# A change to a kernel

A Trainium2 kernel in raw Bass. Each change is traced through the code before it is run; then its result is given, and at the end why.

## The inputs

From the reference program:

~~~python
kernel_name = 'mk_early_fusion_d2_tok_img1024_r4_ea69bc'
~~~

The reference program's inputs, by name, type and shape:

~~~text
x: float32 [16, 3, 96, 96]
txt: float32 [16, 128, 256]
L0_tok_W: float32 [256, 768]
L0_tok_b: float32 [256]
L0_tok_cls_token: float32 [1, 1, 256]
L0_tok_pos_embedding: float32 [1, 37, 256]
L0_attn_W_attn: float32 [256, 768]
L0_attn_b_attn: float32 [768]
L0_attn_W_proj: float32 [256, 256]
L0_attn_b_proj: float32 [256]
L0_ffn_U1: float32 [256, 64]
L0_ffn_V1: float32 [64, 1024]
L0_ffn_b1: float32 [1024]
L0_ffn_U2: float32 [1024, 64]
L0_ffn_V2: float32 [64, 256]
L0_ffn_b2: float32 [256]
L1_attn_qn_w: float32 [256]
L1_attn_qn_b: float32 [256]
L1_attn_q_w: float32 [256, 256]
L1_attn_q_b: float32 [256]
L1_attn_kvn_w: float32 [256]
L1_attn_kvn_b: float32 [256]
L1_attn_kv_w: float32 [256, 512]
L1_attn_kv_b: float32 [512]
L1_attn_out_w: float32 [256, 256]
L1_attn_out_b: float32 [256]
L1_attn_ln_w: float32 [16]
L1_attn_ln_b: float32 [16]
L1_attn_rh_w: float32 [256, 1]
L1_attn_rh_b: float32 [1]
L1_ffn_gate_w: float32 [256, 8]
L1_ffn_w1: float32 [8, 256, 512]
L1_ffn_w2: float32 [8, 512, 256]
~~~

## The kernel

This version passes the check below. Parts that the changes do not touch are left out, as marked.

~~~python
from contextlib import ExitStack
import concourse.bass as bass
from concourse import mybir
F32 = mybir.dt.float32
F16 = mybir.dt.float16
BF16 = mybir.dt.bfloat16
I32 = mybir.dt.int32
U32 = mybir.dt.uint32
ALU = mybir.AluOpType
ACT = mybir.ActivationFunctionType
AX = mybir.AxisListType
B, T, D = 16, 165, 256
NP, TXT = 36, 128
R = (84, 81)
O = (0, 84)
H, HD = 16, 16
G = 4
NG = H // G
KD = D // 128
# ... lines 20 to 22 left out
PB = 2
# ... lines 24 to 38 left out
    link(nc.vector.scalar_tensor_tensor(out=tmp, in0=y, scalar=-0.5, in1=y, op0=ALU.mult, op1=ALU.mult))
    link(nc.vector.tensor_tensor(tmp, tmp, x, ALU.mult))
    link(nc.vector.scalar_tensor_tensor(out=y, in0=tmp, scalar=1.5, in1=y, op0=ALU.add, op1=ALU.mult))
def rsqrt(nc, link, y, yi, tmp, x):
    rsqrt_guess(nc, link, yi, x)
    for _ in range(3):
        rsqrt_step(nc, link, y, tmp, x)
class Chain:
    def __init__(self, eng, sem, per=0):
        self.eng, self.sem, self.per, self.k, self.turn = eng, sem, per, 0, 0
    def start(self, turn):
        assert not self.per or self.k in (0, self.per), self.k
        self.turn, self.k = turn, 0
    def count(self, ins):
        self.k += 1
        ins.then_inc(self.sem, 1)
    def __call__(self, ins):
        self.count(ins)
        self.hold()
    def hold(self):
        self.eng.wait_ge(self.sem, self.turn * self.per + self.k)
def build_program(nc, a, out):
    with ExitStack() as ctx:
        def sb(name, shape, dt=F32, to=ctx):
            return to.enter_context(nc.sbuf_tensor(name, shape, dt))
# ... lines 64 to 76 left out
        two = (ps_qk, ps_v)
        h = sb("h", [128, 2 * B, D])
        bst = sb("bst", [128, 2 * B, 6])
# ... lines 80 to 85 left out
        ident = sb("ident", [128, 128])
        ident16 = sb("ident16", [128, 128], F16)
        identb = sb("identb", [128, 128], BF16)
        selh = sb("selh", [128, H, R[0]], BF16)
        mask_s = sb("mask_s", [R[0], 2, T], BF16)
        mask_t = sb("mask_t", [128, 2, T], BF16)
        w_qkv = [sb(f"w_qkv{l}", [128, KD, 3 * D + l]) for l in range(2)]
        b_qkv = [sb(f"b_qkv{l}", [R[0], 3 * D]) for l in range(2)]
        w_out = [sb(f"w_out{l}", [128, KD, D]) for l in range(2)]
        b_out = [sb(f"b_out{l}", [128, D], BF16) for l in range(2)]
        ones_b = sb("ones_b", [128, 128], BF16)
        tri = sb("tri", [128, 128], BF16)
        cos_t = [sb(f"cos_t{l}", [R[0], 2, HD]) for l in range(2)]
        sin_t = [sb(f"sin_t{l}", [R[0], 2, HD]) for l in range(2)]
        nrm_w = sb("nrm_w", [128, KD, 2])
        nrm_b = sb("nrm_b", [128, KD, 2])
        nrm_bb = sb("nrm_bb", [128, KD, 2, R[0]])
        ln_w = sb("ln_w", [R[0], HD])
        ln_b = sb("ln_b", [R[0], HD])
        rh_b = sb("rh_b", [R[0], 1])
        u1 = sb("u1", [128, KD, RANK])
# ... lines 107 to 109 left out
        gate = sb("gate", [128, KD, NE])
# ... lines 111 to 119 left out
        loads = {n: sem(f"loaded_{n}") for n in ("embed", "txt", "consts", "attn0", "ffn0", "attn1", "moe")}
        moved = sem("moved")
        st_set = sem("st_set")
# ... lines 123 to 125 left out
        with ExitStack() as e:
            patches = sb("patches", [128, PK, B * NP], to=e)
            w_tok = sb("w_tok", [128, PK, D], to=e)
            pos2 = sb("pos2", [PB * NP, D], to=e)
            tokb = sb("tokb", [PB * NP, D], to=e)
            cls0 = sb("cls0", [1, D], to=e)
            pos0 = sb("pos0", [1, D], to=e)
            stage = sb("stage", [PB * NP, B // PB, D], to=e)
# ... lines 134 to 137 left out
            tri_f = sb("tri_f", [128, 128], to=e)
            selh_f = sb("selh_f", [128, H, R[0]], to=e)
            mask_sf = sb("mask_sf", [R[0], 2, T], to=e)
            mask_tf = sb("mask_tf", [128, 2, T], to=e)
            bias3 = [[sb(f"bias{l}{i}", [1, D], to=e) for i in range(2)] for l in range(2)]
            bias_p = [[sb(f"bias_p{l}{i}", [1, D], BF16, to=e) for i in range(3)] for l in range(2)]
            bias_s = sem("bias_s", e)
            bias_l = sem("bias_l", e)
            bias_z = sem("bias_z", e)
            bias_m = sem("bias_m", e)
            bias_mm = sem("bias_mm", e)
            bb_set = sem("bb_set", e)
            bias_done = sem("bias_done", e)
            with nc.Block() as block:
                @block.sync
                def _(sp):
                    L = loads["embed"]
                    sp.dma_start(patches[:, 0:3, :], a["patches"][:, 0:3, :]).then_inc(L, 16)
                    sp.dma_start(w_tok[:, :, :], a["w_tok"]).then_inc(L, 16)
                    sp.dma_start(patches[:, 3:6, :], a["patches"][:, 3:6, :]).then_inc(L, 16)
                    for i in range(PB):
                        sp.dma_start(pos2[NP * i:NP * i + NP, :], a["pos"][1:NP + 1, :]).then_inc(L, 16)
                    sp.dma_start(tokb[:, :], a["tok_b"].partition_broadcast(PB * NP)).then_inc(L, 16)
                    sp.dma_start(cls0[:, :], a["cls"]).then_inc(L, 16)
                    sp.dma_start(pos0[:, :], a["pos"][0:1, :]).then_inc(L, 16)
                    for l in range(2):
                        sp.dma_start(bias3[l][0][:, :], a[f"b_out{l}"]).then_inc(bias_s, 16)
                    L = loads["txt"]
                    n0 = R[0] - NP - 1
                    sp.dma_start(h[NP + 1:R[0], 0:2 * B:2, :], a["txt"][:, 0:n0, :].rearrange("b t d -> t b d")).then_inc(L, 16)
                    sp.dma_start(h[0:R[1], 1:2 * B:2, :], a["txt"][:, n0:TXT, :].rearrange("b t d -> t b d")).then_inc(L, 16)
                    for j in range(B // PB):
                        sp.wait_ge(emb_out, j + 1)
                        for i in range(PB):
                            sp.dma_start(h[1:NP + 1, 2 * (PB * j + i), :], stage[NP * i:NP * i + NP, j, :]).then_inc(moved, 16)
                    sp.wait_ge(bias_l, 10)
                    sp.wait_ge(bias_z, 2)
                    for l in range(2):
                        for i in range(3):
                            sp.dma_start(b_out[l][i:i + 1, :], bias_p[l][i][:, :]).then_inc(bias_m, 16)
                    sp.wait_ge(bias_m, 16 * 6)
                @block.scalar
                def _(act):
                    L = loads["attn0"]
                    act.dma_start(w_qkv[0][:, :, :], a["w_qkv0"]).then_inc(L, 16)
                    act.dma_start(b_qkv[0][:, :], a["b_qkv0"].partition_broadcast(R[0])).then_inc(L, 16)
                    act.dma_start(w_out[0][:, :, :], a["w_out0"]).then_inc(L, 16)
                    L = loads["consts"]
                    for t, n in ((ident, "ident"), (ident16, "ident16"),
                                 (selh_f, "selh"), (tri_f, "tri"), (valid, "valid"), (token_1, "token_1"), (spare_1, "spare_1"), (mask_sf, "mask_s"), (mask_tf, "mask_t"), (cos_t[0], "cos0"),
                                 (sin_t[0], "sin0"), (cos_t[1], "cos1"), (sin_t[1], "sin1")):
                        act.dma_start(t[:], a[n]).then_inc(L, 16)
                    for t, n in ((iota, "iota"), (block_no, "block_no"), (lane_no, "lane_no")):
                        act.dma_start(t[:, :], a[n].partition_broadcast(128)).then_inc(L, 16)
                    L = loads["attn1"]
                    act.dma_start(w_qkv[1][:, :, :], a["w_qkv1"]).then_inc(L, 16)
                    act.dma_start(b_qkv[1][:, :], a["b_qkv1"].partition_broadcast(R[0])).then_inc(L, 16)
                    act.dma_start(w_out[1][:, :, :], a["w_out1"]).then_inc(L, 16)
                    act.dma_start(nrm_w[:, :, :], a["nrm_w"]).then_inc(L, 16)
                    act.dma_start(nrm_b[:, :, :], a["nrm_b"]).then_inc(L, 16)
                    act.dma_start(ln_w[:, :], a["ln_w"].partition_broadcast(R[0])).then_inc(L, 16)
                    act.dma_start(ln_b[:, :], a["ln_b"].partition_broadcast(R[0])).then_inc(L, 16)
                    act.dma_start(rh_b[:, :], a["rh_b"].partition_broadcast(R[0])).then_inc(L, 16)
                    L = loads["ffn0"]
                    act.dma_start(u1[:, :, :], a["u1"]).then_inc(L, 16)
                    act.dma_start(v1[:, :], a["v1"]).then_inc(L, 16)
# ... lines 204 to 209 stand in the diff
                    for j in range(B // PB):
                        if j >= 2:
                            pe.wait_ge(emb_out, j - 1)
                        for k in range(PK):
                            mm = nc.tensor.matmul(ring[j % 2][0:PB * NP, 0, :],
                                                  patches[:, k, PB * NP * j:PB * NP * (j + 1)], w_tok[:, k, :],
                                                  start=(k == 0), stop=(k == PK - 1))
                        mm.then_inc(emb_mm, 1)
                    pe.wait_ge(bb_set, 4)
                    pe.wait_ge(loads["attn1"], 16 * 8)
                    for col, n, which in ((0, D, 0), (D, D, 1), (2 * D, D, 1)):
                        o = (ps_qk if col < 512 else ps_v)[0:R[0], col % 512:col % 512 + n]
                        for k in range(KD):
                            mm = nc.tensor.matmul(o, nrm_bb[:, k, which, :], w_qkv[1][:, k, col:col + n],
                                                  start=(k == 0), stop=(k == KD - 1))
                    mm.then_inc(bias_mm, 1)
                @block.vector
                def _(dve):
                    nc.vector.memset(zeros[:, :], 0.0).then_inc(zeros_set, 1)
                    nc.vector.memset(bst[:, :, :], 1.0).then_inc(st_set, 1)
                    dve.wait_ge(loads["embed"], 16 * 8)
                    nc.vector.tensor_tensor(cls0[:, :], cls0[:, :], pos0[:, :], ALU.add).then_inc(emb_add, 1)
                    nc.vector.tensor_tensor(pos2[:, :], pos2[:, :], tokb[:, :], ALU.add).then_inc(emb_add, 1)
# ... lines 233 to 273 stand in the diff
            link(nc.vector.tensor_tensor(vtmp[:, cols], vtmp[:, cols], vtmp[:, cols], ALU.mult))
            link(nc.vector.tensor_tensor(var[:, cols], bst[:, cols, 2], bst[:, cols, 5], ALU.add))
            link(nc.vector.tensor_scalar(vtmp[:, cols], vtmp[:, cols], 0.25, None, ALU.mult))
            link(nc.vector.scalar_tensor_tensor(out=var[:, cols], in0=var[:, cols], scalar=1.0 / D, in1=vtmp[:, cols], op0=ALU.mult, op1=ALU.add))
            link(nc.vector.tensor_scalar(mean[:, cols], mean[:, cols], 0.5, None, ALU.mult))
            link(nc.vector.tensor_scalar(vtmp[:, cols], var[:, cols], EPS, None, ALU.add))
            rsqrt(nc, link, rs[:, cols], rs[:, cols].bitcast(I32), vtmp2[:, cols], vtmp[:, cols])
            if second:
                link(nc.vector.tensor_tensor(vtmp2[:, cols], rs[:, cols], rs[:, cols], ALU.mult))
                link(nc.vector.tensor_tensor(vtmp2[:, cols], vtmp2[:, cols], var[:, cols], ALU.mult))
                link(nc.vector.tensor_scalar(vtmp2[:, cols], vtmp2[:, cols], EPS, None, ALU.add))
                rsqrt(nc, link, vtmp[:, cols], vtmp[:, cols].bitcast(I32), ratio[:, cols], vtmp2[:, cols])
                link(nc.vector.tensor_tensor(rs[:, cols], rs[:, cols], vtmp[:, cols], ALU.mult))
                link(nc.vector.tensor_tensor(ratio[:, cols], vtmp[:, cols], vtmp2[:, cols], ALU.mult))
        def tile_norms(dve, link, g):
            t0, t1 = HALVES[g]
            dve.wait_ge(hm_loaded[g], 16 * (g + 1))
            for t in range(t0, t1):
                nc.vector.bn_stats(bst[:, t, :], hm[:, t, :]).then_inc(tile_stats, 1)
            dve.wait_ge(tile_stats, t1)
            row_norms(dve, link, cols=slice(t0, t1))
        def row_stats(dve, b, resid_done):
            for c in range(2):
                dve.wait_ge(st_set, 1)
                dve.wait_ge(resid_done, b * 2 + c + 1)
                nc.vector.bn_stats(bst[0:R[c], bass.ds(b * 2 + c, 1), :].squeeze(1), h[0:R[c], bass.ds(b * 2 + c, 1), :].squeeze(1))
        def normed(b, c, xhat, done):
            r, t = R[c], 2 * b + c
            nc.vector.tensor_scalar(xhat[0:r, c, :], h[0:r, bass.ds(t, 1), :],
                                    mean[0:r, bass.ds(t, 1)], rs[0:r, bass.ds(t, 1)], ALU.subtract, ALU.mult).then_inc(done, 1)
        def attention(layer):
            causal = layer == 0
            with ExitStack() as e:
                def s_(name):
                    return sem(f"{name}_{layer}", e)
                def t_(name, shape, dt=F32):
                    return sb(f"{name}_{layer}", shape, dt, e)
# ... lines 311 to 313 left out
                xT = two_of("xT", [128, KD, T])
                qk = t_("qk", [R[0], 2, 2 * H, HD])
                ru = two_of("ru", [R[0], 2, 2 * H, HD])
                rw = t_("rw", [R[0], 2, 2 * H, HD])
                hl = t_("hl", [R[0], 2, 2 * H, 4, HD], F16)
                v_row = two_of("v_row", [R[0], 2, D])
                vaug = two_of("vaug", [R[0], 2, H, 32])
                kst = two_of("kst", [128, H // 2, 166], F16)
                qA = two_of("qA", [128, H // 2, 166], F16)
                qB = two_of("qB", [128, H // 2, 166], F16)
                mx = t_("mx", [R[0], 2, H])
                nm = t_("nm", [R[0], 2, H], BF16)
                nmT = two_of("nmT", [128, T], BF16)
# ... lines 327 to 329 left out
                y = t_("y", [R[0], 2, H, HD])
                yT = t_("yT", [128, KD, T])
                if layer == 1:
                    per = two_of("per", [R[0], 2])
# ... lines 334 to 337 left out
                    hx = t_("hx", [R[0], 2, 2 * H])
# ... lines 339 to 342 left out
                chain_s = s_("chain") if layer == 1 else None
                set_ok, ones_ok = s_("buffers_set"), s_("ones_set")
# ... lines 345 to 348 left out
                if layer == 1:
# ... lines 350 to 365 left out
                def q_of(hd, p):
                    return (qA, qB)[hd % 2][p]
                def key_cols(c):
                    return R[0] if causal and c == 0 else T
                def first_q(c):
                    return O[c] if causal else 0
                def run(eng, turn):
                    for t in range(-4, 3):
                        turn(t, t % 2, lambda k, t=t: 0 <= t + k < B)
                    n = (B - 7) // 2
# ... lines 376 to 378 left out
                    for t in range(2 * n + 3, B + 1):
                        turn(t, t % 2, lambda k, t=t: 0 <= t + k < B)
                with nc.Block() as block:
                    @block.sync
                    def _(sp):
                        if causal:
                            sp.wait_ge(zeros_set, 1)
                            sp.dma_start(h_rows[NTOK:NTOK + BK, :], zeros[:, :]).then_inc(spare_cleared, 16)
                            return
                        def send(b, sent):
                            sp.wait_ge(resid_done, b * 2 + 2)
                            for c in range(2):
                                sp.dma_start(h_rows[0:NTOK, :].rearrange("(b t) d -> t b d", t=T)[O[c]:O[c] + R[c], bass.ds(b, 1), :],
                                             h[0:R[c], bass.ds(b * 2 + c, 1), :]).then_inc(sent, 16)
                        done = -(-128 * HALVES[0][1] // T)
                        with sp.Fori(0, done) as i:
                            send(i, rows_sent[0])
                        sp.wait_ge(rows_sent[0], 16 * 2 * done)
                        t0, t1 = HALVES[0]
                        sp.dma_start(hm[:, t0:t1, :], h_rows[0:128 * t1, :].rearrange("(t p) d -> p t d", p=128)).then_inc(hm_loaded[0], 16)
                        with sp.Fori(done, B) as i:
                            send(i, rows_sent[1])
                        sp.wait_ge(rows_sent[1], 16 * 2 * (B - done))
                        sp.wait_ge(hm_set, 1)
                        t0, t1 = HALVES[1]
                        sp.dma_start(hm[:, t0:t1 - 1, :], h_rows[128 * t0:128 * (t1 - 1), :].rearrange("(t p) d -> p t d", p=128)).then_inc(hm_loaded[1], 16)
                        sp.dma_start(hm[0:rows_of(NT - 1), NT - 1, :], h_rows[128 * (NT - 1):NTOK, :]).then_inc(hm_loaded[1], 16)
                    @block.vector
                    def _(dve):
                        link = Chain(dve, start_l)
# ... lines 409 to 429 stand in the diff
                        start, link = link, Chain(dve, chain_s, 17 if layer == 1 else 0)
                        def xhats(b, p):
                            wait(dve, xhatT_done, b * 1)
                            for c in range(2):
                                normed(b, c, xhat, xhat_ready)
                        def qk_in(b, c):
                            r = R[c]
                            dve.wait_ge(qk_done, b * 2 + c + 1)
                            wait(dve, roped, b * 2)
                            nc.vector.tensor_tensor(qk[0:r, c, :, :].rearrange("r h d -> r (h d)"), ps_qk[0:r, :],
                                                    b_qkv[layer][0:r, 0:512], ALU.add).then_inc(qk_read, 1)
                        def v_in(b, p, c):
# ... lines 442 to 444 left out
                            nc.vector.tensor_tensor(v_row[p][0:r, c, :], ps_v[0:r, 0:D], b_qkv[layer][0:r, 512:768], ALU.add).then_inc(v_read, 1)
                            if layer == 1:
                                nc.vector.tensor_tensor(per[p][0:r, c:c + 1], ps_v[0:r, D:D + 1], ratio[0:r, bass.ds(b * 2 + c, 1)],
                                                        ALU.mult).then_inc(per_ready, 1)
                        def q_in(b, p, c):
                            r = R[c]
                            dve.wait_ge(qT_done, b * 2 + c + 1)
                            nc.vector.tensor_copy(qA[p][0:64, :, O[c]:O[c] + r], stacked(v16, 0, 64, r)).then_inc(qa_ready, 1)
                        def head_means(b, p):
# ... lines 454 to 457 left out
                            for c in range(2):
                                r = R[c]
                                dve.wait_ge(summed, b * 2 + c + 1)
                                nc.vector.tensor_scalar(hs2[0:r, c, :], hs1[0:r, c, :], -1.0 / HD, None, ALU.mult).then_inc(mean_ready, 1)
# ... lines 462 to 466 left out
                        def radii(b, p):
                            link.start(b)
                            dve.wait_ge(per_ready, b * 2 + 2)
                            link(nc.vector.tensor_scalar(per[p][:, :], per[p][:, :], rh_b[:, 0:1], 0.01, ALU.add, ALU.mult))
                            link(nc.vector.tensor_scalar(per[p][:, :], per[p][:, :], 0.5, 2.0, ALU.max, ALU.min))
                            link(nc.vector.tensor_tensor(rad2[:, :], per[p][:, :], per[p][:, :], ALU.mult))
                        def variances(b, p):
                            for c in range(2):
                                r = R[c]
                                dve.wait_ge(sq_summed, b * 2 + c + 1)
                                link.count(nc.vector.tensor_scalar(hx[0:r, c, :], hsq[p][0:r, c, :], rad2[0:r, c:c + 1], 1.0 / HD, ALU.mult, ALU.mult))
                            link.hold()
                            link(nc.vector.tensor_scalar(hv[:, :, :], hx[:, :, :], EPS, None, ALU.add))
# ... lines 480 to 482 left out
                        def scale_heads(b, p):
                            for c in range(2):
                                r = R[c]
                                nc.vector.tensor_scalar(hz[0:r, c, :], hy[0:r, c, :], per[p][0:r, c:c + 1], None, ALU.mult).then_inc(scale_ready, 1)
                            for c in range(2):
                                r = R[c]
                                dve.wait_ge(scale_ready, b * 2 + c + 1)
                                nc.vector.tensor_tensor(ru[p][0:r, c, :, :], ru[p][0:r, c, :, :],
                                                        hz[0:r, c, :].unsqueeze(2).to_broadcast([r, 2 * H, HD]), ALU.mult).then_inc(scaled, 1)
                        def lows(b, p):
                            for c in range(2):
                                r = R[c]
                                dve.wait_ge(hi_ready, b * 2 + c + 1)
                                nc.vector.tensor_tensor(hl[0:r, c, :, 1, :], ru[p][0:r, c, :, :], hl[0:r, c, :, 0, :],
                                                        ALU.subtract).then_inc(lo_ready, 1)
# ... lines 498 to 505 left out
                        def max_rows(b):
                            dve.wait_ge(max_done, b * 8 + 8)
                            for c in range(2):
                                nc.vector.tensor_scalar(nm[0:R[c], c, :], mx[0:R[c], c, :], -1.0, None, ALU.mult).then_inc(nm_ready, 1)
                        def maxima_in(b):
                            dve.wait_ge(nmT_done, b * 1 + 1)
                            wait(dve, st_ready, b * 8)
                            for p in range(2 if causal else 1):
                                nc.vector.tensor_copy(nmT[p][0:H, :], ob16[0:H, 0:T]).then_inc(nmT_ready, 1)
                        def normalize(b, c):
# ... lines 516 to 518 left out
                            nc.vector.reciprocal(den[0:r, c, :], o[:, :, HD:HD + 1].squeeze(2)).then_inc(den_ready, 1)
                            dve.wait_ge(den_ready, b * 2 + c + 1)
                            nc.vector.tensor_tensor(y[0:r, c, :, :], o[:, :, 0:HD],
                                                    den[0:r, c, :].unsqueeze(2).to_broadcast([r, H, HD]), ALU.mult).then_inc(y_ready, 1)
# ... lines 523 to 528 left out
                        def turn(s, p, on):
# ... lines 530 to 535 left out
                            if on(2) and layer == 1:
# ... lines 537 to 541 left out
                            for i in range(8):
# ... lines 543 to 546 left out
                                if on(2) and layer == 1:
# ... lines 548 to 560 left out
                                if on(2) and causal and i == 4:
                                    lows(s + 2, p)
                                if on(3) and layer == 1 and i == 6:
                                    head_means(s + 3, 1 - p)
                            if on(1):
                                max_rows(s + 1)
                            if on(2) and not causal:
                                lows(s + 2, p)
                            if on(-1) and causal:
                                row_stats(dve, s - 1, resid_done)
                            if layer == 1 and not on(2) and not on(1) and on(0):
                                tile_norms(dve, start, 0)
# ... lines 573 to 578 stand in the diff
                            cs = cos_t[layer][0:r, c, :].unsqueeze(1).to_broadcast([r, 2 * H, HD])
                            pool.wait_ge(qk_read, b * 2 + c + 1)
                            wait(pool, lo_ready, b * 2 - 2)
                            nc.gpsimd.tensor_tensor(ru[p][0:r, c, :, :], qk[0:r, c, :, :], cs, ALU.mult).then_inc(rope_parts, 1)
                            if layer == 1:
                                wait(pool, sq_summed, b * 2)
                            for half in range(2):
                                o = slice(8 * half, 8 * half + 8)
                                i = slice(8 - 8 * half, 16 - 8 * half)
                                sn = sin_t[layer][0:r, c, o].unsqueeze(1).to_broadcast([r, 2 * H, 8])
                                nc.gpsimd.tensor_tensor(rw[0:r, c, :, o], qk[0:r, c, :, i], sn, ALU.mult).then_inc(rope_parts, 1)
                            pool.wait_ge(rope_parts, b * 6 + 3 * c + 3)
                            nc.gpsimd.tensor_tensor(ru[p][0:r, c, :, :], ru[p][0:r, c, :, :], rw[0:r, c, :, :], ALU.add).then_inc(roped, 1)
                        def centre(b, p):
                            for c in range(2):
                                r = R[c]
                                pool.wait_ge(mean_ready, b * 2 + c + 1)
                                nc.gpsimd.tensor_tensor(ru[p][0:r, c, :, :], ru[p][0:r, c, :, :],
                                                        hs2[0:r, c, :].unsqueeze(2).to_broadcast([r, 2 * H, HD]), ALU.add).then_inc(centred, 1)
                        def weigh_heads(b, p):
                            for c in range(2):
                                r = R[c]
                                pool.wait_ge(scaled, b * 2 + c + 1)
                                nc.gpsimd.tensor_tensor(ru[p][0:r, c, :, :], ru[p][0:r, c, :, :],
                                                        ln_w[0:r, :].unsqueeze(1).to_broadcast([r, 2 * H, HD]), ALU.mult).then_inc(weighted, 1)
                                pool.wait_ge(weighted, b * 2 + c + 1)
                                nc.gpsimd.tensor_tensor(ru[p][0:r, c, :, :], ru[p][0:r, c, :, :],
                                                        ln_b[0:r, :].unsqueeze(1).to_broadcast([r, 2 * H, HD]), ALU.add).then_inc(shifted, 1)
                        def turn(s, p, on):
# ... lines 608 to 610 left out
                            if on(2) and layer == 1:
                                weigh_heads(s + 2, p)
                            if on(3) and layer == 1:
                                centre(s + 3, 1 - p)
                        run(pool, turn)
                    @block.scalar
                    def _(act):
                        act.wait_ge(set_ok, 11 if layer == 1 else 8)
                        def v_keep(b, p, c):
# ... lines 620 to 622 left out
                            nc.scalar.copy(vaug[p][0:r, c, :, 0:HD], v_row[p][0:r, c, :].rearrange("r (h d) -> r h d", h=H)).then_inc(v_kept, 1)
                        def k_in(b, p, c):
                            r = R[c]
                            act.wait_ge(kT_done, b * 2 + c + 1)
                            nc.scalar.copy(kst[p][:, :, O[c]:O[c] + r], stacked(t16, r=r)).then_inc(k_ready, 1)
                            act.wait_ge(qT_done, b * 2 + c + 1)
                            nc.scalar.copy(qB[p][64:128, :, O[c]:O[c] + r], stacked(v16, 64, 128, r)).then_inc(qb_ready, 1)
                        def exps(b, m):
# ... lines 631 to 634 left out
                            nc.scalar.activation(prob[g % 2][c][0:r, :, q0:T], st_tile[0:r, :, q0:T], ACT.Exp,
                                                 scale=HD ** -0.5).then_inc(exp_done, 1)
                        def out_in(b, p, g):
                            act.wait_ge(pv_done, b * 4 + g + 1)
                            nc.scalar.copy(oT[p][:, g, :], ps_o[:, 0:T]).then_inc(oT_ready, 1)
# ... lines 640 to 643 left out
                        def highs(b, p, c):
                            r = R[c]
                            if layer == 1:
# ... lines 647 to 650 left out
                            nc.scalar.copy(hl[0:r, c, :, 0, :], ru[p][0:r, c, :, :]).then_inc(hi_ready, 1)
                        def turn_in(done, b, dst, ready):
                            act.wait_ge(done, b * 1 + 1)
                            nc.scalar.copy(dst[:, :, :], ps_t[:, 0:336].rearrange("p (k t) -> p k t", k=KD)[:, :, 0:T]).then_inc(ready, 1)
                        def turn(s, p, on):
# ... lines 656 to 663 left out
                            for i in range(8):
# ... lines 665 to 673 left out
                                if on(2) and i in ((2, 3) if causal else (6, 7)):
                                    highs(s + 2, p, i - (2 if causal else 6))
                            if on(0):
                                out_in(s, p, NG - 1)
                            if on(3) and layer == 1:
# ... lines 679 to 681 left out
                    @block.tensor
                    def _(pe):
                        pe.wait_ge(loads["consts"], 16 * 16)
                        pe.wait_ge(loads["attn0"], 48)
                        pe.wait_ge(set_ok, 11 if layer == 1 else 8)
                        pe.wait_ge(ones_ok, 4 if causal else 2)
# ... lines 688 to 712 left out
                        def stacks(b, c):
                            r = R[c]
                            if c == 0:
                                wait(pe, xT_ready, min(b + 3, B) if isinstance(b, int) else b + 3)
                                wait(pe, resid_done, b * 2 - 4)
                                wait(pe, v_taken, min(b * 2 + 4, 2 * B) if isinstance(b, int) else b * 2 + 4)
# ... lines 719 to 752 left out
                        def scores_T(b, p, m):
                            g, c = divmod(m, 2)
                            r, q0 = R[c], first_q(c)
                            if m == 0:
                                pe.wait_ge(nmT_ready, b * (2 if causal else 1) + (2 if causal else 1))
# ... lines 758 to 782 left out
                        def project(b, c):
# ... lines 784 to 788 left out
                            nc.tensor.matmul(two[c][0:r, 0:D], ones_b[:, 0:r], b_out[layer][:, :], start=False, stop=True).then_inc(proj_done, 1)
# ... lines 790 to 837 left out
        def feed_forward():
            with ExitStack() as e:
# ... lines 840 to 844 left out
                start_l, set_ok = sem("start_l_f", e), sem("set_ok_f", e)
# ... lines 846 to 855 left out
                with nc.Block() as block:
                    @block.vector
                    def _(dve):
                        nc.vector.memset(pT[RANK:RANK + 1, :], 1.0).then_inc(set_ok, 1)
                        nc.vector.memset(qT[RANK:RANK + 1, :], 1.0).then_inc(set_ok, 1)
                        row_norms(dve, Chain(dve, start_l))
                        def turn(s, on):
# ... lines 863 to 872 left out
                            if on(2):
                                wait(dve, p_done, s + 2)
                                dve.wait_ge(xhatT_done, s + 3)
                                nc.vector.tensor_copy(xT[:, :, :], ps_t[:, 0:336].rearrange("p (k t) -> p k t", k=KD)[:, :, 0:T]).then_inc(xT_ready, 1)
# ... lines 877 to 888 left out
                    def _(act):
                        def turn(s, on):
                            if on(0):
                                for i in range(2):
                                    wait(act, q_done, s * 1)
                                    act.wait_ge(h_done, s * 2 + i + 1)
                                    nc.scalar.activation(hT[i][:, :, :], ring[i][:, :, 0:T], ACT.Gelu_apprx_tanh).then_inc(gelu_done, 1)
                        run(act, turn)
                    @block.tensor
                    def _(pe):
                        pe.wait_ge(loads["ffn0"], 16 * 5)
                        pe.wait_ge(set_ok, 2)
# ... lines 901 to 938 left out
        def route(lane_row, lane_add, lane_weight, block_expert, w1, w2):
            with ExitStack() as e:
# ... lines 941 to 952 left out
                before = sb("before", [1, NBK, NE], to=e)
# ... lines 954 to 971 left out
                with nc.Block() as block:
                    @block.sync
                    def _(sp):
                        for x in range(NE):
                            sp.dma_start(w1[:, x, :, :], a["w1"][:, x, :, :]).then_inc(loads["moe"], 16)
                            sp.dma_start(w2[:, x, :, :], a["w2"][:, x, :, :]).then_inc(loads["moe"], 16)
                        sp.wait_ge(xhat_ready, NT)
                        full = NTOK // 128
                        sp.dma_start(x_rows[0:128 * full, :].rearrange("(t p) d -> p t d", p=128), xr[:, 0:full, :]).then_inc(rows_written, 16)
                        sp.dma_start(x_rows[128 * full:NTOK, :], xr[0:NTOK - 128 * full, full, :]).then_inc(rows_written, 16)
                        sp.wait_ge(rows_written, 32)
                    @block.vector
                    def _(dve):
                        link = Chain(dve, chain_s)
                        nc.vector.memset(taken[:, NT, :], 0.0).then_inc(taken_set, 1)
                        for g, (t0, t1) in enumerate(HALVES):
                            if g:
                                tile_norms(dve, link, g)
                            for t in range(t0, t1):
                                nc.vector.tensor_scalar(xr[:, t, :], hm[:, t, :], mean[:, t:t + 1], rs[:, t:t + 1],
                                                        ALU.subtract, ALU.mult).then_inc(xhat_ready, 1)
# ... lines 993 to 1007 left out
                        nc.vector.tensor_tensor(ex[:, :], best[1][:, :], best[0][:, :], ALU.subtract).then_inc(diff_done, 1)
                        link(nc.vector.tensor_tensor(val[:, :, :], hot[0][:, :, :], hot[1][:, :, :], ALU.add))
                        dve.wait_ge(taken_set, 1)
                        nc.vector.tensor_tensor(taken[:, 0:NT, :], val[:, :, :], over(valid), ALU.mult).then_inc(taken_ready, 1)
# ... lines 1012 to 1027 left out
                        for i in range(2):
# ... lines 1029 to 1038 left out
                            nc.vector.tensor_tensor(in_lane[i][:, :, :], idx[:, :].unsqueeze(2).to_broadcast([128, NT, BK]),
                                                    lane_no[:, :].unsqueeze(1).to_broadcast([128, NT, BK]), ALU.is_equal).then_inc(marks_ready, 1)
# ... lines 1041 to 1053 left out
                    def _(act):
                        def turn(t, p):
                            wait(act, lg_done, t - 1)
                            act.wait_ge(xhatT_done, t + 1)
                            nc.scalar.copy(xT[p][:, :, :], turned[p][:, 0:KD * 128].rearrange("p (k t) -> p k t", k=KD)).then_inc(xT_ready, 1)
                        for t in range(3):
                            turn(t, t % 2)
                        with act.Fori(0, (NT - 3) // 2) as i:
                            turn(i * 2 + 3, 1)
                            turn(i * 2 + 4, 0)
                        act.wait_ge(diff_done, 1)
                        nc.scalar.activation(ex[:, :], ex[:, :], ACT.Exp).then_inc(exp_done, 1)
                    @block.tensor
                    def _(pe):
# ... lines 1068 to 1098 left out
        def experts(lane_row, lane_add, lane_weight, block_expert, w1, w2):
            with ExitStack() as e:
# ... lines 1101 to 1119 left out
                with nc.Block() as block:
                    @block.sync
                    def _(sp):
                        sp.wait_ge(y_added, 16 * NBK)
                        sp.dma_start(out.rearrange("b t d -> (b t) d"), h_rows[0:NTOK, :]).then_inc(out_sent, 16)
                        sp.wait_ge(out_sent, 16)
                    @block.gpsimd
                    def _(pool):
                        pool.wait_ge(spare_cleared, 16)
                        for t in range(-3, NBK + 1):
                            if 0 <= t + 3 < NBK:
                                wait(pool, xT_done, t + 2)
                                pool.indirect_dma_start(x_in[(t + 3) % 2][:, :], None, x_rows,
                                                        bass.IndirectOffsetOnAxis(ap=lane_row[:, t + 3:t + 4], axis=0)).then_inc(x_loaded[(t + 3) % 2], 16)
                            if t - 1 >= 0:
                                pool.wait_ge(y_ready, t)
                                wait(pool, y_added, 16 * (t - 1))
                                pool.indirect_dma_start(h_rows, bass.IndirectOffsetOnAxis(ap=lane_add[:, t - 1:t], axis=0), y_out[(t - 1) % 2][:, :], None,
                                                        compute_op=ALU.add).then_inc(y_added, 16)
                    @block.tensor
                    def _(pe):
                        pe.wait_ge(loads["moe"], 16 * 2 * NE)
# ... lines 1142 to 1173 left out
                    def _(act):
                        def turn(t, p, half, on):
                            if on(2):
                                act.wait_ge(xT_done, t + 3)
                                wait(act, h_done, t + 1)
                                nc.scalar.copy(xT[p][:, :, :], ps_t[:, 0:KD * 128].rearrange("p (k t) -> p k t", k=KD)).then_inc(xT_ready, 1)
                            if on(1):
                                act.wait_ge(h_done, t + 2)
                                wait(act, hT_done, t * 1)
                                nc.scalar.activation(hs[1 - p][:, :], two[1 - p][:, :], ACT.Silu).then_inc(silu_done, 1)
                        run(act, turn, 2)
                    @block.vector
                    def _(dve):
                        def turn(t, p, half, on):
                            if on(0):
                                dve.wait_ge(hT_done, t + 1)
                                wait(dve, y_done, t - 1)
                                nc.vector.tensor_copy(hT[p][:, :, :], hT_bank.rearrange("p (m t) -> p m t", t=128)).then_inc(hT_ready, 1)
                                dve.wait_ge(y_done, t + 1)
                                wait(dve, y_added, t * 16 - 16)
                                nc.vector.tensor_scalar(y_out[p][:, :], y_bank[p], lane_weight[:, bass.ds(t, 1)], None, ALU.mult).then_inc(y_ready, 1)
                        run(dve, turn, 0)
# ... lines 1196 to 1209 left out
def layouts(v):
# ... lines 1211 to 1233 left out
    selh = np.zeros((128, H, R[0]), f)
    for k in range(H):
        selh[k, k] = 1.0
        selh[32:32 + R[0], k] = np.eye(R[0])
    mask_t = np.zeros((128, 2, T), f)
# ... lines 1239 to 1278 left out
~~~

## The check

Each version is built for the chip and then run in the instruction-level simulator with its race detector on. The run must end, and the outputs must be finite and agree with the reference within bounds. A version can fail by a data race, a semaphore race, a deadlock, NaN or inf, wrong values, a read of memory that it has not written, or a refusal by the build. The simulator fills memory that was never written with NaN and refuses most reads of bytes that still belong to an earlier tile.

## Change 1, to the kernel above

~~~diff
--- before.py
+++ after.py
@@ -204,6 +204,9 @@
                     act.dma_start(u2[:, :, :], a["u2"]).then_inc(L, 16)
                     act.dma_start(v2[:, :], a["v2"]).then_inc(L, 16)
                     act.dma_start(gate[:, :, :], a["gate"]).then_inc(L, 16)
+                    act.wait_ge(loads["consts"], 16 * 16)
+                    for t, x in ((identb, ident), (tri, tri_f), (selh, selh_f), (mask_s, mask_sf), (mask_t, mask_tf)):
+                        nc.scalar.copy(t[:], x[:])
                 @block.tensor
                 def _(pe):
                     pe.wait_ge(loads["embed"], 16 * 8)
@@ -233,41 +236,44 @@
                     dve.wait_ge(emb_add, 2)
                     nc.vector.tensor_copy(h[0:1, 0:2 * B:2, :],
                                           cls0[:, :].unsqueeze(1).to_broadcast([1, B, D])).then_inc(cls_done, 1)
+                    dve.wait_ge(loads["txt"], 32)
+                    dve.wait_ge(st_set, 1)
                     for j in range(B // PB):
+                        for t in range(2 * PB * j + 1, 2 * PB * (j + 1), 2):
+                            nc.vector.bn_stats(bst[0:R[1], t, :], h[0:R[1], t, :])
                         dve.wait_ge(emb_mm, j + 1)
                         nc.vector.tensor_tensor(stage[:, j, :], ring[j % 2][0:PB * NP, 0, :], pos2[:, :],
                                                 ALU.add).then_inc(emb_out, 1)
-                    dve.wait_ge(loads["attn1"], 16 * 8)
-                    for k in range(KD):
-                        for w in range(2):
-                            nc.vector.tensor_copy(nrm_bb[:, k, w, :], nrm_b[:, k, w:w + 1].to_broadcast([128, R[0]])).then_inc(bb_set, 1)
-                    dve.wait_ge(loads["consts"], 16 * 16)
-                    nc.vector.memset(ones_b[:, :], 1.0)
-                    for l in range(2):
-                        nc.vector.memset(b_out[l][:, :], 0.0).then_inc(bias_z, 1)
-                    dve.wait_ge(bias_s, 32)
-                    link = Chain(dve, bias_l)
-                    for l in range(2):
-                        x, rest = bias3[l]
-                        link(nc.vector.tensor_copy(bias_p[l][0][:, :], x[:, :]))
-                        link(nc.vector.tensor_tensor(rest[:, :], x[:, :], bias_p[l][0][:, :], ALU.subtract))
-                        link(nc.vector.tensor_copy(bias_p[l][1][:, :], rest[:, :]))
-                        link(nc.vector.tensor_tensor(x[:, :], rest[:, :], bias_p[l][1][:, :], ALU.subtract))
-                        link(nc.vector.tensor_copy(bias_p[l][2][:, :], x[:, :]))
-                    for t, x in ((identb, ident), (tri, tri_f), (selh, selh_f), (mask_s, mask_sf), (mask_t, mask_tf)):
-                        nc.vector.tensor_copy(t[:], x[:])
-                    dve.wait_ge(loads["txt"], 32)
-                    dve.wait_ge(st_set, 1)
                     dve.wait_ge(cls_done, 1)
                     dve.wait_ge(moved, 16 * B)
-                    for t in range(2 * B):
-                        nc.vector.bn_stats(bst[0:R[t % 2], t, :], h[0:R[t % 2], t, :])
+                    for t in range(0, 2 * B, 2):
+                        nc.vector.bn_stats(bst[0:R[0], t, :], h[0:R[0], t, :])
+                    dve.wait_ge(loads["attn1"], 16 * 8)
                     dve.wait_ge(bias_mm, 1)
                     nc.vector.tensor_tensor(b_qkv[1][:, 0:512], b_qkv[1][:, 0:512], ps_qk[0:R[0], :], ALU.add)
                     nc.vector.tensor_tensor(b_qkv[1][:, 512:768], b_qkv[1][:, 512:768], ps_v[0:R[0], 0:D], ALU.add)
+                @block.gpsimd
+                def _(pool):
+                    nc.gpsimd.memset(ones_b[:, :], 1.0)
+                    for l in range(2):
+                        nc.gpsimd.memset(b_out[l][:, :], 0.0).then_inc(bias_z, 1)
+                    pool.wait_ge(bias_s, 32)
+                    link = Chain(pool, bias_l)
+                    for l in range(2):
+                        x, rest = bias3[l]
+                        link(nc.gpsimd.tensor_copy(bias_p[l][0][:, :], x[:, :]))
+                        link(nc.gpsimd.tensor_tensor(rest[:, :], x[:, :], bias_p[l][0][:, :], ALU.subtract))
+                        link(nc.gpsimd.tensor_copy(bias_p[l][1][:, :], rest[:, :]))
+                        link(nc.gpsimd.tensor_tensor(x[:, :], rest[:, :], bias_p[l][1][:, :], ALU.subtract))
+                        link(nc.gpsimd.tensor_copy(bias_p[l][2][:, :], x[:, :]))
+                    pool.wait_ge(loads["attn1"], 16 * 8)
                     for k in range(KD):
-                        nc.vector.tensor_scalar(w_qkv[1][:, k, 0:D], w_qkv[1][:, k, 0:D], nrm_w[:, k, 0:1], None, ALU.mult)
-                        nc.vector.tensor_scalar(w_qkv[1][:, k, D:3 * D], w_qkv[1][:, k, D:3 * D], nrm_w[:, k, 1:2], None, ALU.mult)
+                        for w in range(2):
+                            nc.gpsimd.tensor_copy(nrm_bb[:, k, w, :], nrm_b[:, k, w:w + 1].to_broadcast([128, R[0]])).then_inc(bb_set, 1)
+                    pool.wait_ge(bias_mm, 1)
+                    for k in range(KD):
+                        nc.gpsimd.tensor_scalar(w_qkv[1][:, k, 0:D], w_qkv[1][:, k, 0:D], nrm_w[:, k, 0:1], None, ALU.mult)
+                        nc.gpsimd.tensor_scalar(w_qkv[1][:, k, D:3 * D], w_qkv[1][:, k, D:3 * D], nrm_w[:, k, 1:2], None, ALU.mult)
         def row_norms(dve, link, second=False, cols=slice(0, 2 * B)):
             link(nc.vector.tensor_tensor(mean[:, cols], bst[:, cols, 1], bst[:, cols, 4], ALU.add))
             link(nc.vector.tensor_tensor(vtmp[:, cols], bst[:, cols, 1], bst[:, cols, 4], ALU.subtract))
@@ -409,21 +415,11 @@
                         if layer == 1:
                             nc.vector.memset(hm[:, NT - 1, :], 0.0).then_inc(hm_set, 1)
                         for p in range(2):
-                            nc.vector.memset(vaug[p][:, :, :, :], 0.0).then_inc(set_ok, 1)
                             nc.vector.memset(qA[p][64:128, :, :], 0.0).then_inc(set_ok, 1)
                             nc.vector.memset(qB[p][0:64, :, :], 0.0).then_inc(set_ok, 1)
-                            nc.vector.memset(nmT[p][:, :], 0.0).then_inc(set_ok, 1)
-                            if layer == 1:
-                                nc.vector.memset(per[p][:, :], 1.0).then_inc(set_ok, 1)
-                        if layer == 1:
-                            nc.vector.memset(hx[:, :, :], 1.0).then_inc(set_ok, 1)
-                        dve.wait_ge(set_ok, 11 if layer == 1 else 8)
-                        for p in range(2):
-                            nc.vector.memset(vaug[p][:, :, :, HD:HD + 1], 1.0).then_inc(ones_ok, 1)
-                            if causal:
-                                nc.vector.tensor_copy(nmT[p][:, :], mask_t[:, p, :]).then_inc(ones_ok, 1)
                         row_norms(dve, link, second=layer == 1)
                         dve.wait_ge(loads["attn0"], 48)
+                        dve.wait_ge(set_ok, 11 if layer == 1 else 8)
                         dve.wait_ge(ones_ok, 4 if causal else 2)
                         if layer == 1:
                             dve.wait_ge(loads["attn1"], 16 * 8)
@@ -573,6 +569,18 @@
                         run(dve, turn)
                     @block.gpsimd
                     def _(pool):
+                        for p in range(2):
+                            nc.gpsimd.memset(vaug[p][:, :, :, :], 0.0).then_inc(set_ok, 1)
+                            nc.gpsimd.memset(nmT[p][:, :], 0.0).then_inc(set_ok, 1)
+                            if layer == 1:
+                                nc.gpsimd.memset(per[p][:, :], 1.0).then_inc(set_ok, 1)
+                        if layer == 1:
+                            nc.gpsimd.memset(hx[:, :, :], 1.0).then_inc(set_ok, 1)
+                        pool.wait_ge(set_ok, 11 if layer == 1 else 8)
+                        for p in range(2):
+                            nc.gpsimd.memset(vaug[p][:, :, :, HD:HD + 1], 1.0).then_inc(ones_ok, 1)
+                            if causal:
+                                nc.gpsimd.tensor_copy(nmT[p][:, :], mask_t[:, p, :]).then_inc(ones_ok, 1)
                         pool.wait_ge(loads["consts"], 16 * 16)
                         def rope(b, p, c):
                             r = R[c]
~~~

### Trace

1. Hunks in diff order.
 (a) ACT, first block: waits `consts` 256, then copies ident, tri_f, selh_f, mask_sf and mask_tf into their bf16 tiles.
 (b) DVE, first block: the `txt` and `st_set` waits move up, the odd-tile `bn_stats` enter the embedding loop, and the bias split, nrm_bb, casts and weight scaling leave.
 (c) A new gpsimd section takes ones_b, b_out, bias_p, nrm_bb (`bb_set`) and the w_qkv[1] scaling.
 (d) DVE in attention loses the vaug, nmT, per and hx memsets and the ones/mask writes.
 (e) Pool in attention gains them (`set_ok`, `ones_ok`).

2. Hunk (a). Does 256 cover the sources? The first tuple names ident, ident16, selh, tri, valid, token_1, spare_1, mask_s, mask_t, cos0, sin0, cos1 and sin1, which is 13. Three broadcasts follow, giving 16 DMAs and a count of 256. All are issued by ACT ahead of this wait, so it cannot block its own producer. Each copy is fp32 SBUF to bf16 SBUF with equal shapes, an ordinary ACT copy with cast. No increment is attached. The replaced DVE copies had none either; the ordering to later blocks rests on the block end joining engines, which the unsignalled DVE `bn_stats` results already need.

3. The removed DVE wait on `consts`. Does DVE still read consts data unordered? In the first block DVE reads cls0, pos0, pos2, tokb, h, PSUM and b_qkv[1], none from consts. Later DVE uses of valid and lane_no come in other blocks, after ACT has observed all 256. The question closes on ACT's wait plus the block end.

4. Hunk (b), loop trips. j=0 gives t in range(1,4,2): 1, 3. j=3 gives 13, 15. j=7 gives 29, 31. All 16 odd tiles are covered once, and `range(0, 2 * B, 2)` covers the even ones.
 - Odd tiles read `h[0:81, t, :]`, written by the second `txt` DMA alone; `wait_ge(loads["txt"], 32)` covers both DMAs.
 - The `moved` DMAs write `h[1:37, 2*(2j+i)]`, even tiles, and the cls copy writes even tiles on partition 0. There is no overlap with the odd reads.
 - Even reads stand behind `cls_done`, `moved` 16*16=256 (8×2 DMAs×16) and the same txt wait.
 - `bst` was memset with `st_set` and waited on before the first write.

5. Could the earlier txt wait hang? SP issues both txt DMAs before `sp.wait_ge(emb_out, j + 1)`. PE needs only `embed` for j=0 and 1, then emb_out j-1. DVE's text wait depends on no compute, so no cycle forms.

6. Hunk (c), bias chain. `bias_z` reaches 2 from the two b_out memsets. The chain makes 5 operations × 2 layers, so `bias_l` ends at 10, matching SP's waits 10 and 2 before the b_out DMAs. Each link waits for its own completion, so the warning in the Trainium skill's GPSIMD Engine Reference about consecutive Pool instructions not forming a barrier is met; these operands also sit on one partition. `bias_s` 32 is two DMAs that SP issues early. All operands are SBUF, legal for Pool.

7. nrm_bb and weights. Pool waits `attn1` 128: w_qkv, b_qkv, w_out, nrm_w, nrm_b, ln_w, ln_b and rh_b are 8 DMAs. Four copies raise `bb_set` to 4; PE waits for 4 and 128, then reads nrm_bb and w_qkv[1]. The increment is on the last of the six matmuls, and TensorE matmuls complete in program order (the Trainium skill's TensorE page). Pool waits `bias_mm` 1 before overwriting w_qkv[1], so the write-after-read closes. DVE adds PSUM into b_qkv[1] after attn1 and bias_mm, a different tile.

8. A lost order: earlier, `bb_set` was raised by DVE after all eight ring reads. Now Pool may raise it early, so PE can start the bias matmuls into ps_qk and ps_v while DVE still reads ring[0] or ring[1] for j=6 and 7. Do they share a bank? The Trainium skill's PSUM page makes same-bank access by two engines in one quadrant an error. The PSUM allocation lines are left out. The printed shapes point to separate banks: `ring[..][.., 0, :]` is 256 wide, and `two = (ps_qk, ps_v)` names other tiles. Nothing printed makes ps_qk or ps_v a view of ring, so no fault can be shown here.
 PE's own reuse of ring is unchanged, through `pe.wait_ge(emb_out, j - 1)`.

9. Hunks (d) and (e), counts. DVE gives qA and qB for p=0,1: 4. Pool gives vaug and nmT: 4, total 8 for layer 0. Layer 1 adds per×2 and hx: 11. Both match `11 if layer == 1 else 8`, which Pool, DVE, ACT and PE all use. Each waiter needs the full total, so the mixed order of two engines' increments cannot satisfy it early. `ones_ok` gets 2 for vaug, plus 2 nmT copies when causal: 4. That matches PE and DVE.

10. Cross-engine use of the moved tiles.
 - vaug: Pool's column HD write follows the full set_ok wait, and ACT's `v_keep` writes columns 0:16 after set_ok as well. These are disjoint columns, and PE is behind ones_ok.
 - nmT: the mask copy overwrites rows 0:128 after the memset, under the Pool wait. DVE's `maxima_in` writes rows 0:16 only after DVE's own `ones_ok` wait.
 - per, hx: DVE writes them after its set_ok wait, now placed after `row_norms`. `row_norms` touches bst, mean, var, vtmp, rs and ratio only, so nothing is read too soon.
 - mask_t is written by ACT in the previous block.

11. Deadlock in attention: DVE's four memsets precede any wait on Pool; Pool's wait for 8 or 11 needs only those and its own. DVE then waits on Pool, which needs nothing further from DVE to raise ones_ok. No cycle. The memset bf16 and fp32 operands are SBUF, and no space is added.

12. Weighing: counts agree, removed waits are covered, and no operand leaves SBUF on Pool. The riskiest new access is PE's bias matmul into ps_qk/ps_v running beside DVE's last ring reads, separated only by their being different PSUM tiles. The riskiest SBUF access, the w_qkv[1] scaling, closes on `pool.wait_ge(bias_mm, 1)`. The forecast is a pass, with a residual chance of a race from the unseen PSUM layout.

Verdict before the run: it passes the check (chance of passing: 86 in 100).

### Result

The version passed the check.

## Why change 1 passed

A near version failed with a data race:

~~~text
RaceCondition: Serialization hazard (Pool instruction with Q7 core 4 writing SBUF partitions 64-79 then Pool instruction with Q7 core 0 writing SBUF partitions 64-79): the earlier instruction is Pool instruction #27 and engine Pool is only synchronized with Pool instructions through #26 when the current instruction issues; two Q7 cores both reading, or both writing, the same 16 SBUF partitions at the same time can corrupt data and hang the Pool engine (seen on trn2 hardware). Make the Pool engine wait for the earlier instruction's completion before it issues the current one.
Earlier instruction:
[cut]
~~~

From that version to this one:

~~~diff
--- before.py
+++ after.py
@@ -415,4 +415,7 @@
                         if layer == 1:
                             nc.vector.memset(hm[:, NT - 1, :], 0.0).then_inc(hm_set, 1)
+                        for p in range(2):
+                            nc.vector.memset(qA[p][64:128, :, :], 0.0).then_inc(set_ok, 1)
+                            nc.vector.memset(qB[p][0:64, :, :], 0.0).then_inc(set_ok, 1)
                         row_norms(dve, link, second=layer == 1)
                         dve.wait_ge(loads["attn0"], 48)
@@ -569,6 +572,4 @@
                         for p in range(2):
                             nc.gpsimd.memset(vaug[p][:, :, :, :], 0.0).then_inc(set_ok, 1)
-                            nc.gpsimd.memset(qA[p][64:128, :, :], 0.0).then_inc(set_ok, 1)
-                            nc.gpsimd.memset(qB[p][0:64, :, :], 0.0).then_inc(set_ok, 1)
                             nc.gpsimd.memset(nmT[p][:, :], 0.0).then_inc(set_ok, 1)
                             if layer == 1:
~~~

The place where this change could most easily have broken is the set of memsets moved to Pool in attention. Q7 cores are counted from the operand's start partition, so a Pool memset of `qA[p][64:128, :, :]` puts core 0 on partitions 64-79. A memset over all 128 partitions, such as the `nmT[p]` one, puts core 4 there. Without a wait between two such instructions, both cores can write the same 16 partitions at once.

The near version put `nc.gpsimd.memset(qA[p][64:128, :, :], 0.0)` on Pool among memsets that start at partition 0. The message names exactly that pattern: core 4, then core 0, on partitions 64-79, with Pool synchronized only through #26 when #27 is the earlier instruction. The pair is likely the p=0 `vaug` memset, which covers 84 partitions from 0 and so has core 4 on 64-79, followed directly by the p=0 `qA` memset. The p=0 `nmT` memset and the p=1 `qA` memset have the same overlap.

The passing version keeps both on the Vector engine: `nc.vector.memset(qA[p][64:128, :, :], 0.0).then_inc(set_ok, 1)`. In the Pool lines that the change adds, every operand whose start partition is printed starts at partition 0, so core k always means the same 16 partitions. The counts still agree: 4 on DVE plus 4 or 7 on Pool give 8 or 11. The deciding rule comes from the message.

On a chip. No chip run of this version is shown, and a pass in the simulator leaves that open.

The trace in hindsight. The forecast was right, but the trace did not reach the place that could break. Step 9 settled the counts and step 10 the waits around the moved tiles; neither asked which partitions each Pool core takes. Step 6 cited the Pool barrier warning only for the bias chain, and no step applied it to the unwaited run of memsets.

Step 10 is false in saying that `row_norms` touches bst, mean, var, vtmp, rs and ratio only: the printed lines also write and read `vtmp2`. The slip does no harm, because `vtmp2` is none of the moved tiles.

Step 8 rested on the left-out PSUM allocation; the pass settles that doubt for the simulator only.

To carry over. When work moves to Pool, list the start partition of each neighbouring operand: two Pool instructions with no completion wait between them and different starts can put two Q7 cores on the same 16 partitions.
